# A change to a kernel

A Trainium2 kernel in raw Bass. Each change is traced through the code before it is run; then its result is given, and at the end why.

## The inputs

From the reference program:

~~~python
kernel_name = 'mk_adj_ffn_d1_adj_r2_be3e5a'
~~~

The reference program's inputs, by name, type and shape:

~~~text
x: float32 [3327, 256]
adj: float32 [3327, 3327]
L0_gnn_Wks: float32 [8, 256, 64]
L0_gnn_Wqs: float32 [8, 256, 64]
L0_gnn_Wvs: float32 [8, 256, 64]
L0_gnn_Wo: float32 [8, 64, 256]
L0_ffn_gw1: float32 [256, 128]
L0_ffn_gb1: float32 [128]
L0_ffn_gw2: float32 [128, 8]
L0_ffn_gb2: float32 [8]
L0_ffn_we1: float32 [8, 256, 512]
L0_ffn_be1: float32 [8, 512]
L0_ffn_we2: float32 [8, 512, 256]
L0_ffn_be2: float32 [8, 256]
~~~

## The kernel

This version passes the check below. Parts that the changes do not touch are left out, as marked.

~~~python
from contextlib import ExitStack
import concourse.bass as bass
from concourse import mybir
F32 = mybir.dt.float32
F16 = mybir.dt.float16
BF16 = mybir.dt.bfloat16
I32 = mybir.dt.int32
ALU = mybir.AluOpType
ACT = mybir.ActivationFunctionType
AX = mybir.AxisListType.X
P = 128
NODES = 3327
TILES = -(-NODES // P)
CHUNKS = TILES // 2
N = TILES * P
C = 2 * P
D = 256
KT = D // P
H, DK = 8, 64
PAIRS = H // 2
EPS = 1e-5
MASKED = 1e16
VW = 2 * DK + 1
E, HID = 8, 512
MT = HID // P
TOP = 2
BLOCKS = TOP * TILES + E
DEPTH = 4
assert BLOCKS % DEPTH == 0
TABLE = {"upper": P, "rows": P, "blocks": BLOCKS, "multiples": TILES, "uses": TOP * TILES, "row": 1, "spare": 1}
TABLES = sum(TABLE.values())
AT = H * DK // P
HI, LO = 0, 1
LOADS = ((0, 5), (5, 10), (10, CHUNKS))
GROUPS = [4, 3, 3, 3, 3, 3, 3, 4]
FIRST = [sum(GROUPS[:g]) for g in range(len(GROUPS))]
NG = len(GROUPS)
assert sum(GROUPS) == TILES and NG % 2 == 0
MAXCOLS = 512
MAXBLOCKS = -(-N // MAXCOLS)
PIECE = 2 * N // H
WITH_GROUP = {6: (2, range(0, 1)), 7: (2, range(1, 3)), 8: (2, range(3, 5)), 1: (1, range(5, 7)),
              2: (1, range(7, 9)), 3: (1, range(9, 11)), 4: (1, range(11, 13)), 5: (1, range(13, 14))}
assert 2 * MAXBLOCKS == 14
POOL_GROUPS = (3,)
DVE_GROUPS = tuple(g for g in range(NG) if g not in POOL_GROUPS)
RING = 2 * MAXBLOCKS + 2
assert RING % 2 == 0
def by_twos(eng, body):
    with eng.Fori(0, CHUNKS // 2) as two:
        for i in range(2):
            body(two * 2 + i, i)
class Normalise:
    def __init__(self, sems, turned_in, src, stats, xT, half, small, rows_stored=None):
        self.s, self.turned_in, self.src, self.stats, self.xT = sems, turned_in, src, stats, xT
        self.xn, self.rows = half
# ... lines 57 to 59 left out
    def moments_of(self, v, loaded):
        s, work, std, stats = self.s, self.work, self.std, self.stats
        for (first, end), sem in loaded:
# ... lines 63 to 68 left out
        v.tensor_tensor(work[:, 1, :], m0, m1, ALU.add).then_inc(s["chain"], 1)
        v.tensor_tensor(work[:, 2, :], m0, m1, ALU.subtract).then_inc(s["chain"], 1)
        v.tensor_tensor(work[:, 3, :], q0, q1, ALU.add).then_inc(s["chain"], 1)
        v.wait_ge(s["chain"], 3)
        v.tensor_scalar(self.moments[:, :], work[:, 1, :], 0.5, None, ALU.mult).then_inc(s["chain"], 1)
        v.tensor_tensor(work[:, 4, :], work[:, 2, :], work[:, 2, :], ALU.mult).then_inc(s["chain"], 1)
        v.tensor_scalar(work[:, 0, :], work[:, 3, :], 1.0 / D, EPS, ALU.mult, ALU.add).then_inc(s["chain"], 1)
        v.wait_ge(s["chain"], 6)
        v.tensor_scalar(work[:, 1, :], work[:, 4, :], 0.25, None, ALU.mult).then_inc(s["chain"], 1)
        v.wait_ge(s["chain"], 7)
        v.tensor_tensor(work[:, 0, :], work[:, 0, :], work[:, 1, :], ALU.add).then_inc(s["moments"], 1)
# ... lines 80 to 94 left out
    def centre(self, v, c, i):
        v.wait_ge(self.s["xl"], c + 1)
        for u in range(2):
            v.tensor_scalar(self.xn[:, i, u, :], self.src[:, c * 2 + u, :], self.moments[:, bass.ds(c * 2 + u, 1)],
                            self.rstd[:, bass.ds(c * 2 + u, 1)], ALU.subtract, ALU.mult).then_inc(self.s["xn"], 1)
    def high(self, a, c, i):
        a.wait_ge(self.s["xn"], c * 2 + 2)
        a.wait_ge(self.turned_in[i], (c - i) * 8 + 16)
        if self.rows_stored:
            a.wait_ge(self.rows_stored[i], (c - i) * 8 + 16)
        a.activation(self.xh[:, i], self.xn[:, i], ACT.Copy).then_inc(self.s["xh"], 1)
    def low(self, v, c, i):
        v.wait_ge(self.s["xh"], c + 1)
        v.tensor_tensor(self.xl[:, i], self.xn[:, i], self.xh[:, i], ALU.subtract).then_inc(self.s["xl"], 1)
    def turn(self, sp, c, i):
        sp.wait_ge(self.s["xl"], c + 3)
# ... lines 111 to 115 left out
    def wait_turned(self, pe, c, i):
        pe.wait_ge(self.turned_in[i], (c - i) * 8 + 32)
def over_ahead(eng, prepare, use):
    for c in range(2):
        prepare(c, c)
# ... lines 121 to 127 left out
def project(nc, x, adj, w_qk, w_v, eye, q_dram, K, K2, V, spare):
    with ExitStack() as ctx:
        def sb(name, shape, dt):
            return ctx.enter_context(nc.sbuf_tensor(name, shape, dt))
        def ps(name, shape, dt):
            return ctx.enter_context(nc.psum_tensor(name, shape, dt))
        def sem(name):
            return ctx.enter_context(nc.semaphore(name))
# ... lines 136 to 159 left out
        stored = [[sem(f"{what}_stored{half}") for what in ("q_hi", "q_lo", "k_hi", "k_lo")] for half in range(2)]
# ... lines 161 to 163 left out
        def _(sp):
            for (first, end), loaded in zip(LOADS, x_loaded):
                tiles = slice(2 * first, 2 * end)
                sp.dma_start(x_all[:, tiles, :], x.rearrange("(t p) d -> p t d", p=P)[:, tiles, :]).then_inc(loaded, 16)
            sp.dma_start(wqk32, w_qk).then_inc(w_loaded, 16)
            sp.dma_start(wv32, w_v).then_inc(w_loaded, 16)
            for half in range(2):
                for done in stored[half]:
                    sp.sem_inc(done, 16)
            def store_chunk(c):
                for half in range(2):
                    pairs, heads = slice(half * 2, half * 2 + 2), slice(half * 4, half * 4 + 4)
                    sp.wait_ge(qk_free, c * PAIRS + half * 2 + 4)
                    for part in (HI, LO):
                        sp.dma_start(q_dram[part, pairs, :, c, :].rearrange("a d n -> d a n"),
                                     qk[0:DK, part, pairs, :]).then_inc(stored[half][part], 16)
                        sp.dma_start(K[part * DK:(part + 1) * DK, heads, bass.ds(c * C, C)],
                                     qk[DK:P, part, pairs, :].rearrange("d p (a n) -> d (p a) n", a=2)).then_inc(stored[half][2 + part], 16)
            normal.begin(sp)
            over_ahead(sp, lambda c, i: normal.turn(sp, c, i), lambda c, i: store_chunk(c))
            sp.wait_ge(norm["xn"], TILES)
            for c in range(H):
                sp.dma_start(spare[:, c * PIECE:(c + 1) * PIECE], adj[c]).then_inc(adj_in, 16)
            for half in range(2):
                for done in stored[half]:
                    sp.wait_ge(done, 16 * (1 + CHUNKS))
            sp.wait_ge(adj_in, 16 * H)
        @block.gpsimd
        def _(g):
            g.memset(K2[:, :, :], 0.0).then_inc(consts, 1)
            g.wait_ge(consts, 1)
            g.memset(K2[DK:DK + 1, :, :], 1.0).then_inc(consts, 1)
            g.wait_ge(consts, 2)
            g.memset(V[:, :, :, DK:DK + 1], 1.0).then_inc(consts, 1)
            g.wait_ge(consts, 3)
            g.wait_ge(w_hi, 1)
            g.tensor_tensor(wqk[:, LO], wqk32, wqk[:, HI], ALU.subtract).then_inc(w_lo, 1)
            g.tensor_tensor(wv[:, LO], wv32, wv[:, HI], ALU.subtract).then_inc(w_lo, 1)
        @block.vector
        def _(v):
            v.wait_ge(w_loaded, 32)
            v.tensor_scalar(wqk32[:, :, :, 0:DK], wqk32[:, :, :, 0:DK], DK ** -0.5, None, ALU.mult).then_inc(split_in, 1)
            normal.moments_of(v, list(zip(LOADS, x_loaded)))
            v.sem_inc(qk_free, 2)
            v.sem_inc(v_free, 2)
            def normalise(c, i):
                normal.centre(v, c, i)
                normal.low(v, c, i)
            def low_halves(c, i):
                for pair in range(PAIRS):
                    v.wait_ge(qk_hi, c * PAIRS + pair + 1)
                    v.tensor_tensor(qk[:, LO, pair, :], qk_ps[:, pair % 2, :], qk[:, HI, pair, :],
                                    ALU.subtract).then_inc(qk_free, 1)
                for u in range(2):
                    v.wait_ge(v_hi, c * 2 + u + 1)
                    v.tensor_tensor(V[:, c * 2 + u, :, DK + 1:VW],
                                    v_ps[:, u, :].rearrange("p (h d) -> p h d", h=H),
                                    V[:, c * 2 + u, :, 0:DK], ALU.subtract).then_inc(v_free, 1)
            over_ahead(v, normalise, low_halves)
        @block.scalar
        def _(a):
            a.wait_ge(split_in, 1)
            a.activation(wqk[:, HI], wqk32, ACT.Copy)
            a.activation(wv[:, HI], wv32, ACT.Copy).then_inc(w_hi, 1)
            normal.deviation(a)
            def high_halves(c, i):
                for pair in range(PAIRS):
                    a.wait_ge(qk_done, c * PAIRS + pair + 1)
                    for done in stored[pair // 2]:
                        a.wait_ge(done, 16 * (c + 1))
                    a.activation(qk[:, HI, pair, :], qk_ps[:, pair % 2, :], ACT.Copy).then_inc(qk_hi, 1)
                for u in range(2):
                    a.wait_ge(v_done, c * 2 + u + 1)
                    a.activation(V[:, c * 2 + u, :, 0:DK],
                                 v_ps[:, u, :].rearrange("p (h d) -> p h d", h=H), ACT.Copy).then_inc(v_hi, 1)
            over_ahead(a, lambda c, i: normal.high(a, c, i), high_halves)
        @block.tensor
        def _(pe):
            pe.wait_ge(w_lo, 2)
            def project_chunk(c, i):
                normal.wait_turned(pe, c, i)
                for pair in range(PAIRS):
                    pe.wait_ge(qk_free, c * PAIRS + pair + 1)
                    for i in range(2):
                        for n, (wp, xp, k) in enumerate((wp, xp, k) for k in range(KT)
                                                        for wp, xp in ((HI, HI), (HI, LO), (LO, HI))):
                            last = pe.matmul(qk_ps[:, pair % 2, i * C:(i + 1) * C], wqk[:, wp, k, 2 * pair + i, :],
                                             xT[:, bass.ds(c * 2, 2), xp, k, :],
                                             start=(n == 0), stop=(n == 3 * KT - 1))
                    last.then_inc(qk_done, 1)
                for u in range(2):
                    pe.wait_ge(v_free, c * 2 + u + 1)
                    for n, (wp, xp, k) in enumerate((wp, xp, k) for k in range(KT)
                                                    for wp, xp in ((HI, HI), (LO, HI), (HI, LO))):
                        last = pe.matmul(v_ps[:, u, :], xT[:, c * 2 + u, xp, k, :],
                                         wv[:, wp, k, :], start=(n == 0), stop=(n == 3 * KT - 1))
                    last.then_inc(v_done, 1)
            by_twos(pe, project_chunk)
            project_chunk(CHUNKS - 1, 0)
def attend(nc, adj, adj_t, eye, q_dram, K, K2, V, spare, att_dram):
    with ExitStack() as ctx:
        def sb(name, shape, dt):
            return ctx.enter_context(nc.sbuf_tensor(name, shape, dt))
        def ps(name, shape, dt):
            return ctx.enter_context(nc.psum_tensor(name, shape, dt))
        def sem(name):
            return ctx.enter_context(nc.semaphore(name))
        masks = [sb("mask0", [P, 2, 2 * N], BF16)[:, :, :],
                 spare[:, :].bitcast(BF16).rearrange("p (a n) -> p a n", a=2)]
        Q = sb("Q", [P, 2, H, C], F16)
        Q2 = sb("Q2", [P, 2, C], F16)
        prob = sb("prob", [P, 2, 4 * C], F32)
        prob_hl = sb("prob_hl", [P, 2, 2, 4 * C], F16)
        stage = sb("stage", [P, 2, PIECE], F32)
        out_sb = sb("out_sb", [P, 2, 2, VW], F32)
        att = sb("att", [P, 2, 2 * DK], F32)
        inv = sb("inv", [P, 2, 2], F32)
# ... lines 281 to 283 left out
        ident = sb("ident16", [P, P], F16)
        identb = sb("identb", [P, P], BF16)
        diag = sb("diag", [P, P], BF16)
        lift = sb("lift", [P, 1], F32)
        scores = ps("scores", [P, 2, 4 * C], F32)
        ring = ps("ring", [P, 2, MAXCOLS], F32)
        outp = ps("outp", [P, 2, 2, C], F32)
        eye_in, q_in, q2_in, k2_in = sem("eye_in"), sem("q_in"), [sem("q2_in0"), sem("q2_in1")], [sem("k2_in0"), sem("k2_in1")]
        const_v, const_a, const_p = sem("const_v"), sem("const_a"), sem("const_p")
        stage_in, piece_done = sem("stage_in"), sem("piece_done")
        turned_in = [sem(f"turned_in{i}") for i in range(H // 2)]
        diag_done = sem("diag_done")
        ring_full, ring_free = sem("ring_full"), sem("ring_free")
        rowmax_done, neg_done, row_done = sem("rowmax_done"), sem("neg_done"), sem("row_done")
        scores_done, probs_done, used = sem("scores_done"), sem("probs_done"), sem("used")
        lo_done, pool_lo_done = sem("lo_done"), sem("pool_lo_done")
        out_copied, inv_done, att_done, att_sum, stored = (sem("out_copied"), sem("inv_done"), sem("att_done"),
                                                           sem("att_sum"), sem("stored"))
        block = ctx.enter_context(nc.Block())
        def over_pairs(eng, pair_of_steps):
            def chunk(c, parity, last):
                with eng.Fori(0, PAIRS - 1) as pair:
                    pair_of_steps(c * H + pair * 2, c, pair, parity, parity, last)
                pair_of_steps(c * H + 2 * (PAIRS - 1), c, PAIRS - 1, parity, None if last else 1 - parity, last)
            with eng.Fori(0, CHUNKS // 2) as two:
                chunk(two * 2, 0, False)
                chunk(two * 2 + 1, 1, False)
            chunk(CHUNKS - 1, 0, True)
        def wait_low_half(eng, s, g):
            groups, done = (POOL_GROUPS, pool_lo_done) if g in POOL_GROUPS else (DVE_GROUPS, lo_done)
            eng.wait_ge(done, s * len(groups) + groups.index(g) + 3)
        @block.sync
        def _(sp):
            sp.dma_start(prob[:, 0, 0:P], eye).then_inc(eye_in, 16)
            def load_stage(s):
                sp.dma_start(stage[:, 0, :], adj[s]).then_inc(stage_in, 16)
                sp.dma_start(stage[:, 1, :], adj_t[s]).then_inc(stage_in, 16)
            def load_q(c, parity):
                for half in range(2):
                    sp.dma_start(Q[half * DK:(half + 1) * DK, parity].rearrange("d (a b) n -> d a (b n)", b=2),
                                 q_dram[HI, :, :, c, :].rearrange("a d n -> d a n")).then_inc(q_in, 16)
            def load_q2(u, pair, c):
                sp.dma_start(Q2[0:DK, u, :], q_dram[LO, pair, :, c, u * C:(u + 1) * C]).then_inc(q2_in[u], 16)
            def load_k2(u, pair):
                sp.dma_start(K2[0:DK, u, :], K[0:DK, pair * 2 + u, :]).then_inc(k2_in[u], 16)
            load_q(0, 0)
            sp.wait_ge(const_v, 1)
            load_k2(0, 0)
            load_q2(0, 0, 0)
            for i in range(H // 2):
                sp.wait_ge(piece_done, 2 * (i + 1))
                sp.dma_start(spare[:, 2 * i * PIECE:2 * (i + 1) * PIECE].rearrange("p (k n) -> p k n", k=2),
                             adj_t[2 * i:2 * i + 2].rearrange("k p n -> p k n")).then_inc(turned_in[i], 16)
            load_stage(H)
            def pair_of_steps(step, c, pair, parity, nxt, last):
                for u in range(2):
                    s = step + u
                    final = last and nxt is None and u == 1
                    if not final:
                        sp.wait_ge(scores_done, s * NG + 1)
                        if u == 0:
                            load_k2(1, pair)
                            load_q2(1, pair, c)
                        elif nxt is None or nxt != parity:
                            load_k2(0, 0)
                            load_q2(0, 0, c + 1)
                        else:
                            load_k2(0, pair + 1)
                            load_q2(0, pair + 1, c)
                    if not last:
                        sp.wait_ge(piece_done, (s + H + 1) * 2)
                        load_stage(s + H + 1)
                    if isinstance(pair, int) and u == 0 and not last:
                        load_q(c + 1, 1 - parity)
                sp.wait_ge(att_done, step + 4)
                sp.dma_start(att_dram[c, :, :, bass.ds(pair * 2 * DK, 2 * DK)], att[:, :, :]).then_inc(stored, 16)
            sp.sem_inc(stored, 16)
            over_pairs(sp, pair_of_steps)
            sp.wait_ge(stored, 16 + 16 * CHUNKS * PAIRS)
            sp.wait_ge(stage_in, 32 * ((CHUNKS - 1) * H + 1))
        @block.gpsimd
        def _(g):
            g.memset(neg[:, :, :], 0.0).then_inc(const_p, 1)
            g.memset(lift[:, :], -MASKED).then_inc(const_p, 1)
            def low_half(s, group):
                cols, i = GROUPS[group] * C, group % 2
                g.wait_ge(probs_done, s * NG + group + 3)
                g.tensor_tensor(prob_hl[:, i, LO, 0:cols], prob[:, i, 0:cols], prob_hl[:, i, HI, 0:cols],
                                ALU.subtract).then_inc(pool_lo_done, 1)
            def pair_of_steps(step, c, pair, parity, nxt, last):
                for u in range(2):
                    s = step + u
                    for group in POOL_GROUPS:
                        low_half(s, group)
                    o = out_sb[:, u]
                    g.wait_ge(out_copied, s + 3)
                    g.wait_ge(stored, (s - u) * 8 + 16)
                    g.tensor_tensor(o[:, :, 0:DK], o[:, :, 0:DK], o[:, :, DK + 1:VW], ALU.add).then_inc(att_sum, 1)
                    g.wait_ge(att_sum, s + 1)
                    g.wait_ge(inv_done, s + 1)
                    g.tensor_tensor(att[:, :, u * DK:(u + 1) * DK], o[:, :, 0:DK],
                                    inv[:, u, :].unsqueeze(2).to_broadcast([P, 2, DK]), ALU.mult).then_inc(att_done, 1)
            g.sem_inc(att_done, 2)
            g.sem_inc(pool_lo_done, 2)
            over_pairs(g, pair_of_steps)
        @block.vector
        def _(v):
            v.memset(Q2[:, :, :], 0.0).then_inc(const_v, 1)
            v.wait_ge(eye_in, 16)
            v.tensor_scalar(diag[:, :], prob[:, 0, 0:P], -1.0, 1e38, ALU.add, ALU.mult).then_inc(const_v, 1)
            v.sem_inc(lo_done, 2)
            def block_max(n, parity, b):
                tile, kb = divmod(b, MAXBLOCKS)
                cols = min(MAXCOLS, N - kb * MAXCOLS)
                v.wait_ge(ring_full, n * RING + b + 1)
                v.nop(nofuse=True)
                r = ring[:, b % 2, 0:cols]
                v.tensor_tensor_reduce(r, r, masks[parity][:, 0, bass.ds(tile * N + kb * MAXCOLS, cols)], 1.0, -3e38,
                                       ALU.add, ALU.max, blockmax[:, tile, kb:kb + 1]).then_inc(ring_free, 1)
            def row_max(n):
                v.wait_ge(ring_free, (n + 1) * 2 * MAXBLOCKS)
                v.tensor_reduce(rowmax[:, :], blockmax[:, :, :], AX, ALU.max).then_inc(rowmax_done, 1)
                v.wait_ge(rowmax_done, n + 1)
                v.tensor_scalar(neg[:, :, DK:DK + 1], rowmax[:, :].unsqueeze(2), -1.0, None, ALU.mult).then_inc(neg_done, 1)
            def low_half(s, g):
                n = s * NG + g
                cols = GROUPS[g] * C
                v.wait_ge(probs_done, n + 3)
                v.tensor_tensor(prob_hl[:, g % 2, LO, 0:cols], prob[:, g % 2, 0:cols], prob_hl[:, g % 2, HI, 0:cols],
                                ALU.subtract).then_inc(lo_done, 1)
            def invert(s, u):
                v.wait_ge(out_copied, s + 3)
                v.reciprocal(inv[:, u, :], out_sb[:, u, :, DK]).then_inc(inv_done, 1)
            def raise_diagonal(m):
                v.tensor_tensor(m, m, diag[:, :], ALU.max).then_inc(diag_done, 1)
            def mend(c, parity, block, pieces=(H, 2 * H - 1, 2 * H)):
                if block == 0:
                    v.wait_ge(piece_done, c * 2 * H + pieces[0])
                    raise_diagonal(masks[parity][:, 0, bass.ds(c * 2 * P, P)])
                    v.wait_ge(diag_done, c * 4 + 1)
                elif block == MAXBLOCKS:
                    v.wait_ge(piece_done, c * 2 * H + pieces[1])
                    raise_diagonal(masks[parity][:, 0, bass.ds(N + (c * 2 + 1) * P, P)])
                    v.wait_ge(diag_done, c * 4 + 2)
                elif block == 2 * MAXBLOCKS - 1:
                    v.wait_ge(piece_done, c * 2 * H + pieces[2])
                    for tile in range(2):
                        raise_diagonal(masks[parity][:, 1, bass.ds((c * 2 + tile) * C + tile * P, P)])
            v.wait_ge(const_v, 2)
            v.wait_ge(const_p, 1)
            for b in range(2 * MAXBLOCKS):
                mend(0, 0, b, (H // 2, H, H + H // 2))
                block_max(0, 0, b)
            row_max(0)
            for g in (6, 7, 8):
                for b in WITH_GROUP[g][1]:
                    block_max(1, 0, b)
            low_half(0, 0)
            def pair_of_steps(step, c, pair, parity, nxt, last):
                for u in range(2):
                    s = step + u
                    more = u == 0 or nxt is not None
                    for g in range(1, NG + 1):
                        ahead, blocks = WITH_GROUP.get(g, (0, ()))
                        there = nxt is not None or ahead + u < 2
                        beyond = there and ahead + u >= 2 and nxt != parity
                        for b in blocks if there else ():
                            if beyond and (ahead + u) % 2 == 0:
                                mend(c + 1, nxt, b)
                            block_max(s + ahead, nxt if beyond else parity, b)
                        if g == 5 and more:
                            row_max(s + 1)
                        if g in DVE_GROUPS:
                            low_half(s, g)
                        elif g == NG and more:
                            low_half(s + 1, 0)
                    invert(s, u)
            over_pairs(v, pair_of_steps)
        @block.scalar
        def _(a):
            a.wait_ge(eye_in, 16)
            a.activation(ident[:, :], prob[:, 0, 0:P], ACT.Copy)
            a.activation(identb[:, :], prob[:, 0, 0:P], ACT.Copy).then_inc(const_a, 1)
            a.wait_ge(const_p, 2)
            def mask_piece(n, k, parity, turned):
                a.wait_ge(stage_in, 32 * (n + 1 - H))
                a.activation(masks[parity][:, turned, bass.ds(k * PIECE, PIECE)], stage[:, turned, :],
                             ACT.Identity, bias=lift[:, 0:1], scale=MASKED).then_inc(piece_done, 1)
            def row_copy(n, u):
                for tile in range(2):
                    a.wait_ge(ring_full, n * RING + 2 * MAXBLOCKS + tile + 1)
                    a.activation(Q2[DK:P, u, tile * P:(tile + 1) * P], ring[DK:P, tile, 0:P],
                                 ACT.Copy).then_inc(row_done, 1)
            def exponents(s, g):
                n = s * NG + g
                cols = GROUPS[g] * C
                a.wait_ge(scores_done, n + 2)
                wait_low_half(a, *((s, g - 2) if g > 1 else (s - 1, g - 2 + NG)))
                a.activation(prob[:, g % 2, 0:cols], scores[:, g % 2, 0:cols], ACT.Exp)
                a.wait_ge(used, n + 1)
                a.activation(prob_hl[:, g % 2, HI, 0:cols], scores[:, g % 2, 0:cols], ACT.Exp).then_inc(probs_done, 1)
            def copy_out(s, u):
                a.wait_ge(used, s * NG + NG + 2)
                a.wait_ge(att_done, s + 1)
                a.activation(out_sb[:, u, :, :], outp[:, u, :, 0:VW], ACT.Copy).then_inc(out_copied, 1)
            for turned in range(2):
                for i in range(H // 2):
                    if turned:
                        a.wait_ge(turned_in[i], 16)
                    at = slice(2 * i * PIECE, 2 * (i + 1) * PIECE)
                    a.activation(masks[0][:, turned, at], spare[:, at], ACT.Identity, bias=lift[:, 0:1],
                                 scale=MASKED).then_inc(piece_done, 2)
            a.wait_ge(piece_done, 2 * H)
            a.sem_inc(row_done, 2)
            a.sem_inc(probs_done, 2)
            a.sem_inc(out_copied, 2)
            a.wait_ge(const_v, 1)
            row_copy(0, 0)
            exponents(0, 0)
            def pair_of_steps(step, c, pair, parity, nxt, last):
                for u in range(2):
                    s = step + u
                    more = u == 0 or nxt is not None
                    for g in range(1, NG):
                        if g == 6 and more:
                            row_copy(s + 1, 1 - u)
                        exponents(s, g)
                        if g in (1, 3) and not last:
                            mask_piece(s + H, pair * 2 + u, 1 - parity, g // 2)
                    if more:
                        exponents(s + 1, 0)
                    copy_out(s, u)
            over_pairs(a, pair_of_steps)
        @block.tensor
        def _(pe):
            def max_block(n, h, parity, b):
                tile, kb = divmod(b, MAXBLOCKS)
                cols = min(MAXCOLS, N - kb * MAXCOLS)
                if b < 2:
                    pe.wait_ge(row_done, n * 2 + b + 1)
                else:
                    pe.wait_ge(ring_free, n * 2 * MAXBLOCKS + b - 1)
                pe.matmul(ring[:, b % 2, 0:cols], Q[:, parity, h, tile * P:(tile + 1) * P],
                          K[:, h, kb * MAXCOLS:kb * MAXCOLS + cols], start=True, stop=True).then_inc(ring_full, 1)
            def row_turn(n):
                pe.wait_ge(neg_done, n + 1)
                for tile in range(2):
                    pe.wait_ge(ring_free, (n + 1) * 2 * MAXBLOCKS + tile - 1)
                    pe.matmul(ring[:, tile, 0:P], neg[:, tile, :], ident[:, :],
                              start=True, stop=True).then_inc(ring_full, 1)
            def score(s, u, h, parity, g, i):
                n, t = s * NG + g, FIRST[g] + i
                if i == 0:
                    pe.wait_ge(probs_done, n + 1)
                if i == 0 and g == 0:
                    pe.wait_ge(row_done, s * 2 + 4)
                    pe.wait_ge(q2_in[u], 8 * (s - u) + 16)
                    pe.wait_ge(k2_in[u], 8 * (s - u) + 16)
                o = scores[:, g % 2, i * C:(i + 1) * C]
                pe.matmul(o, K[:, h, t * P:(t + 1) * P], Q[:, parity, h, :], start=True, stop=False)
                pe.matmul(o, K2[:, u, t * P:(t + 1) * P], Q2[:, u, :], start=False, stop=False)
                last = pe.matmul(o, identb[:, :], masks[parity][:, 1, t * C:(t + 1) * C], start=False, stop=True)
                if i == GROUPS[g] - 1:
                    last.then_inc(scores_done, 1)
            def weigh(s, u, h, g, i):
                n, t = s * NG + g, FIRST[g] + i
                if i == 0:
                    wait_low_half(pe, s, g)
                if i == 0 and g == 0:
                    pe.wait_ge(out_copied, s + 1)
                for tile in range(2):
                    at = slice(i * C + tile * P, i * C + (tile + 1) * P)
                    pe.matmul(outp[:, u, tile, 0:VW], prob_hl[:, g % 2, HI, at], V[:, t, h, :],
                              start=(t == 0 and tile == 0), stop=False, skip_group_check=True)
                    last = pe.matmul(outp[:, u, tile, 0:DK + 1], prob_hl[:, g % 2, LO, at], V[:, t, h, 0:DK + 1],
                                     start=False, stop=(t == TILES - 1), skip_group_check=True)
                if i == GROUPS[g] - 1:
                    last.then_inc(used, 1)
            pe.sem_inc(scores_done, 1)
            pe.sem_inc(used, 2)
            pe.wait_ge(const_a, 1)
            pe.wait_ge(q_in, 32)
            for b in range(2 * MAXBLOCKS):
                max_block(0, 0, 0, b)
            row_turn(0)
            for g in (6, 7, 8):
                for b in WITH_GROUP[g][1]:
                    max_block(1, 1, 0, b)
                for i in range(GROUPS[g - 7]) if g > 6 else ():
                    score(0, 0, 0, 0, g - 7, i)
            def pair_of_steps(step, c, pair, parity, nxt, last):
                def the_step(ahead):
                    if ahead < 2:
                        return step + ahead, ahead, pair * 2 + ahead, parity
                    if nxt is None:
                        return None
                    return step + ahead, ahead % 2, (ahead - 2 if nxt != parity else pair * 2 + ahead), nxt
                for u in range(2):
                    s, _, h, _ = the_step(u)
                    for g in range(1, NG + 1):
                        ahead, blocks = WITH_GROUP.get(g, (0, ()))
                        other = the_step(u + ahead)
                        if g == 6 and the_step(u + 1):
                            row_turn(s + 1)
                        def max_blocks():
                            for b in blocks if other else ():
                                if b == 0 and ahead + u == 2 and nxt != parity:
                                    pe.wait_ge(q_in, 32 * (c + 2))
                                max_block(other[0], other[2], other[3], b)
                        if g != 6:
                            max_blocks()
                        scored = the_step(u + (g + 1) // NG)
                        for i in range(GROUPS[(g + 1) % NG]) if scored else ():
                            score(scored[0], scored[1], scored[2], scored[3], (g + 1) % NG, i)
                        if g == 6:
                            max_blocks()
                        for i in range(GROUPS[g - 1]):
                            weigh(s, u, h, g - 1, i)
            pe.wait_ge(piece_done, 2 * H)
            over_pairs(pe, pair_of_steps)
def mix(nc, x, att_dram, xn_dram, y_dram, table_values, w_o, gw1, gb1, gw2, gb2, we1, be1, we2, be2, eye, before, out):
    with ExitStack() as ctx:
        def sb(name, shape, dt):
            return ctx.enter_context(nc.sbuf_tensor(name, shape, dt))
        def ps(name, shape, dt):
            return ctx.enter_context(nc.psum_tensor(name, shape, dt))
        def sem(name):
            return ctx.enter_context(nc.semaphore(name))
# ... lines 612 to 631 left out
        att = sb("att_in", [P, 2, AT * P], F32)
# ... lines 633 to 700 left out
        stage_in, att_in = [sem("stage_in0"), sem("stage_in1")], [sem("att_in0"), sem("att_in1")]
# ... lines 702 to 714 left out
        turned, turned_copied, biased_done, summed = sem("turned"), sem("turned_copied"), sem("biased_done"), sem("summed")
        both, stored = sem("both"), sem("out_stored")
# ... lines 717 to 724 left out
        def load_experts(engine, n, count):
            return [engine.value_load(experts_i[0:1, bass.ds(n + k, 1)], min_val=0, max_val=E - 1) for k in range(count)]
# ... lines 727 to 737 left out
        def _(sp):
            sp.dma_start(small32[:, 0:AT * D].rearrange("p (k n) -> p k n", k=AT), w_o).then_inc(small_in, 16)
            sp.dma_start(small32[:, AT * D:AT * D + KT * P].rearrange("p (k n) -> p k n", k=KT), gw1).then_inc(small_in, 16)
            sp.dma_start(small32[:, AT * D + KT * P:], gw2).then_inc(small_in, 16)
            sp.dma_start(eye32[:, :], eye).then_inc(small_in, 16)
            for u in range(2):
                sp.dma_start(att[:, u, :], att_dram[0, :, u, :]).then_inc(att_in[u], 16)
            sp.dma_start(x1[:, :, :], x.rearrange("(t p) d -> p t d", p=P)).then_inc(x_in, 16)
            sp.dma_start(tables[:, :], table_values).then_inc(tables_in, 16)
            sp.dma_start(gb1_sb[:, :], gb1).then_inc(const_in, 16)
            sp.dma_start(gb2_sb[:, :], gb2.to_broadcast([P, E])).then_inc(const_in, 16)
            sp.dma_start(be1_sb[:, :, :], be1).then_inc(const_in, 16)
            sp.dma_start(be2_sb[:, :, :].rearrange("p e d -> p (e d)"), be2.to_broadcast([P, E * D])).then_inc(const_in, 16)
            sp.dma_start(before_sb[:, :, :].rearrange("p e d -> p (e d)"), before.to_broadcast([P, E * E])).then_inc(const_in, 16)
            with sp.Fori(1, CHUNKS) as c:
                for u in range(2):
                    sp.wait_ge(att_lo, c * 2 + u - 1)
                    sp.dma_start(att[:, u, :], att_dram[c, :, u, :]).then_inc(att_in[u], 16)
            sp.wait_ge(zeroed, 1)
            sp.dma_start(xn_dram[N:N + P].rearrange("p (a n) -> p a n", a=2),
                         zeros[:, :].unsqueeze(1).to_broadcast([P, 2, D])).then_inc(spare_set, 16)
            for i in range(2):
                sp.sem_inc(rows_stored[i], 16)
            normal.begin(sp)
            def store_rows(c, i):
                normal.turn(sp, c, i)
                sp.dma_start(xn_dram[bass.ds(c * C, C)].rearrange("(u p) n -> p u n", p=P),
                             rows[:, i].rearrange("p u a d -> p u (a d)")).then_inc(rows_stored[i], 16)
            by_twos(sp, store_rows)
            store_rows(CHUNKS - 1, 0)
            sp.wait_ge(rows_stored[0], 16 * (2 + CHUNKS // 2))
            sp.wait_ge(rows_stored[1], 16 * (1 + CHUNKS // 2))
            sp.wait_ge(spare_set, 16)
            sp.wait_ge(all_stored, 1)
            def load_y(c, i):
                sp.wait_ge(summed, c + 1)
                for k in range(TOP):
                    sp.dma_start(y_back[:, i, k], y_dram[bass.ds(c * C + k * N, C)].rearrange("(u p) d -> p u d", p=P)).then_inc(y_in[i], 16)
            def store_sum(c, i):
                sp.wait_ge(summed, c + 3)
                sp.dma_start(out[bass.ds(c * C, C)].rearrange("(u p) d -> p u d", p=P),
                             x1[:, bass.ds(c * 2, 2), :]).then_inc(stored, 16)
            def last_pass(c, i):
                load_y(c + 1, 1 - i)
                store_sum(c, i)
            load_y(0, 0)
            by_twos(sp, last_pass)
            store_sum(CHUNKS - 1, 0)
            sp.wait_ge(stored, 16 * CHUNKS)
# ... lines 787 to 818 left out
            def take(n, u):
                g.tensor_copy(source[u][:, :], source_i[:, bass.ds(n, 1)]).then_inc(index_set, 1)
# ... lines 821 to 854 left out
        def _(v):
# ... lines 856 to 889 left out
            def over_experts(row):
                return row.unsqueeze(2).to_broadcast([P, TILES, E])
# ... lines 892 to 949 left out
            USES = TOP * TILES
# ... lines 951 to 976 left out
            def low_half(n, u):
                v.wait_ge(hid_hi, n + 1)
                v.tensor_tensor(hid_hl[:, u, LO, :], hid[:, u, :], hid_hl[:, u, HI, :], ALU.subtract).then_inc(hid_lo, 1)
            def weigh(n, u, e):
                i = u % 2
                v.wait_ge(y_done, n + 3)
                v.tensor_tensor(biased[:, i, :], y_ps[:, i, 0:D], be2_sb[:, e, :], ALU.add).then_inc(biased_done, 1)
                v.wait_ge(biased_done, n + 3)
                if not isinstance(n, int) or n >= DEPTH:
                    v.wait_ge(y_stored[u], (n - u) * (16 // DEPTH))
                v.tensor_scalar(y[u], biased[:, i, :], block_weight[:, bass.ds(n, 1)], None, ALU.mult).then_inc(y_ready, 1)
# ... lines 988 to 1065 left out
        def _(pe):
            TERMS = ((HI, HI), (LO, HI), (HI, LO))
# ... lines 1068 to 1153 left out
                def there(ahead):
                    return not isinstance(n, int) or n + ahead < BLOCKS
# ... lines 1156 to 1167 left out
def gat_moe(nc, x, adj, adj_t, w_qk, w_v, w_o, gw1, gb1, gw2, gb2, we1, be1, we2, be2, eye, before, table_values, out):
    q_dram = nc.dram_tensor("q_dram", [2, PAIRS, DK, CHUNKS, 2 * C], F16, kind="Internal").ap()
    att_dram = nc.dram_tensor("att_dram", [CHUNKS, P, 2, H * DK], F32, kind="Internal").ap()
    with (nc.sbuf_tensor("K", [P, H, N], F16) as K, nc.sbuf_tensor("K2", [P, 2, N], F16) as K2,
          nc.sbuf_tensor("V", [P, TILES, H, VW], F16) as V, nc.sbuf_tensor("spare", [P, 2 * N], F32) as spare):
        project(nc, x, adj, w_qk, w_v, eye, q_dram, K, K2, V, spare)
        attend(nc, adj, adj_t, eye, q_dram, K, K2, V, spare, att_dram)
    xn_dram = nc.dram_tensor("xn_dram", [N + P, 2 * D], F16, kind="Internal").ap()
    y_dram = nc.dram_tensor("y_dram", [TOP * N + BLOCKS * P, D], F32, kind="Internal").ap()
    mix(nc, x, att_dram, xn_dram, y_dram, table_values, w_o, gw1, gb1, gw2, gb2, we1, be1, we2, be2, eye, before, out)
def kernel(**inputs):
# ... lines 1179 to 1211 left out
    for name, a in arrays.items():
        a = np.ascontiguousarray(a)
        feeds[f"in_{name}"] = a
        args.append(nc.dram_tensor(f"in_{name}", a.shape, mybir.dt.from_np(a.dtype), kind="ExternalInput").ap())
    out = nc.dram_tensor("out", (N, D), F32, kind="ExternalOutput").ap()
# ... lines 1217 to 1221 left out
~~~

## The check

Each version is built for the chip and then run in the instruction-level simulator with its race detector on. The run must end, and the outputs must be finite and agree with the reference within bounds. A version can fail by a data race, a semaphore race, a deadlock, NaN or inf, wrong values, a read of memory that it has not written, or a refusal by the build. The simulator fills memory that was never written with NaN and refuses most reads of bytes that still belong to an earlier tile. The race detector takes semaphore waits and drains, with what follows from them, as order. Queue order serves between TensorE's matmuls and transposes, except in the row-tile case below; on another engine it does not order a compute instruction's write after an earlier compute instruction's read, whatever the distance. It also counts as data races, when nothing orders them, two engines on one PSUM bank and 32-partition quadrant, reads included; two matmuls from different row tiles of one tiling mode into one bank and quadrant; and two Pool instructions in which different Q7 cores both read or both write the same 16 partitions, the cores being counted from each operand's start partition. A wait on an engine's compute instruction covers its earlier compute instructions. Most reads of SBUF or PSUM bytes last written under another tensor's name are refused, padding included.

## Change 1, to the kernel above

~~~diff
--- before.py
+++ after.py
@@ -32,18 +32,18 @@
 AT = H * DK // P
 HI, LO = 0, 1
 LOADS = ((0, 5), (5, 10), (10, CHUNKS))
-GROUPS = [4, 3, 3, 3, 3, 3, 3, 4]
+GROUPS = [3, 3, 3, 3, 3, 3, 3, 3, 2]
 FIRST = [sum(GROUPS[:g]) for g in range(len(GROUPS))]
 NG = len(GROUPS)
-assert sum(GROUPS) == TILES and NG % 2 == 0
+GCOLS = max(GROUPS) * C
+PROBS = 3
+assert sum(GROUPS) == TILES and NG % 2 == 1 and NG % PROBS == 0
 MAXCOLS = 512
 MAXBLOCKS = -(-N // MAXCOLS)
 PIECE = 2 * N // H
-WITH_GROUP = {6: (2, range(0, 1)), 7: (2, range(1, 3)), 8: (2, range(3, 5)), 1: (1, range(5, 7)),
-              2: (1, range(7, 9)), 3: (1, range(9, 11)), 4: (1, range(11, 13)), 5: (1, range(13, 14))}
+WITH_GROUP = {6: (2, range(0, 1)), 7: (2, range(1, 3)), 8: (2, range(3, 5)), 9: (2, range(5, 6)), 1: (1, range(6, 8)),
+              2: (1, range(8, 10)), 3: (1, range(10, 12)), 4: (1, range(12, 13)), 5: (1, range(13, 14))}
 assert 2 * MAXBLOCKS == 14
-POOL_GROUPS = (3,)
-DVE_GROUPS = tuple(g for g in range(NG) if g not in POOL_GROUPS)
 RING = 2 * MAXBLOCKS + 2
 assert RING % 2 == 0
 def by_twos(eng, body):
@@ -272,8 +272,8 @@
                  spare[:, :].bitcast(BF16).rearrange("p (a n) -> p a n", a=2)]
         Q = sb("Q", [P, 2, H, C], F16)
         Q2 = sb("Q2", [P, 2, C], F16)
-        prob = sb("prob", [P, 2, 4 * C], F32)
-        prob_hl = sb("prob_hl", [P, 2, 2, 4 * C], F16)
+        prob = sb("prob", [P, PROBS, GCOLS], F32)
+        prob_hl = sb("prob_hl", [P, PROBS, 2, GCOLS], F16)
         stage = sb("stage", [P, 2, PIECE], F32)
         out_sb = sb("out_sb", [P, 2, 2, VW], F32)
         att = sb("att", [P, 2, 2 * DK], F32)
@@ -284,7 +284,6 @@
         ident = sb("ident16", [P, P], F16)
         identb = sb("identb", [P, P], BF16)
         diag = sb("diag", [P, P], BF16)
-        lift = sb("lift", [P, 1], F32)
         scores = ps("scores", [P, 2, 4 * C], F32)
         ring = ps("ring", [P, 2, MAXCOLS], F32)
         outp = ps("outp", [P, 2, 2, C], F32)
@@ -296,7 +295,7 @@
         ring_full, ring_free = sem("ring_full"), sem("ring_free")
         rowmax_done, neg_done, row_done = sem("rowmax_done"), sem("neg_done"), sem("row_done")
         scores_done, probs_done, used = sem("scores_done"), sem("probs_done"), sem("used")
-        lo_done, pool_lo_done = sem("lo_done"), sem("pool_lo_done")
+        lo_done = sem("lo_done")
         out_copied, inv_done, att_done, att_sum, stored = (sem("out_copied"), sem("inv_done"), sem("att_done"),
                                                            sem("att_sum"), sem("stored"))
         block = ctx.enter_context(nc.Block())
@@ -309,9 +308,6 @@
                 chunk(two * 2, 0, False)
                 chunk(two * 2 + 1, 1, False)
             chunk(CHUNKS - 1, 0, True)
-        def wait_low_half(eng, s, g):
-            groups, done = (POOL_GROUPS, pool_lo_done) if g in POOL_GROUPS else (DVE_GROUPS, lo_done)
-            eng.wait_ge(done, s * len(groups) + groups.index(g) + 3)
         @block.sync
         def _(sp):
             sp.dma_start(prob[:, 0, 0:P], eye).then_inc(eye_in, 16)
@@ -364,34 +360,40 @@
         @block.gpsimd
         def _(g):
             g.memset(neg[:, :, :], 0.0).then_inc(const_p, 1)
-            g.memset(lift[:, :], -MASKED).then_inc(const_p, 1)
+            g.memset(out_sb[:, :, :, :], 1.0).then_inc(const_p, 1)
             def low_half(s, group):
-                cols, i = GROUPS[group] * C, group % 2
+                cols, i = GROUPS[group] * C, group % PROBS
                 g.wait_ge(probs_done, s * NG + group + 3)
                 g.tensor_tensor(prob_hl[:, i, LO, 0:cols], prob[:, i, 0:cols], prob_hl[:, i, HI, 0:cols],
-                                ALU.subtract).then_inc(pool_lo_done, 1)
+                                ALU.subtract).then_inc(lo_done, 1)
+            def finish(s, u, stores):
+                o = out_sb[:, u]
+                g.wait_ge(out_copied, s + 3)
+                if stores is not None:
+                    g.wait_ge(stored, stores)
+                g.tensor_tensor(o[:, :, 0:DK], o[:, :, 0:DK], o[:, :, DK + 1:VW], ALU.add).then_inc(att_sum, 1)
+                g.wait_ge(att_sum, s + 2)
+                g.wait_ge(inv_done, s + 2)
+                g.tensor_tensor(att[:, :, u * DK:(u + 1) * DK], o[:, :, 0:DK],
+                                inv[:, u, :].unsqueeze(2).to_broadcast([P, 2, DK]), ALU.mult).then_inc(att_done, 1)
             def pair_of_steps(step, c, pair, parity, nxt, last):
                 for u in range(2):
-                    s = step + u
-                    for group in POOL_GROUPS:
-                        low_half(s, group)
-                    o = out_sb[:, u]
-                    g.wait_ge(out_copied, s + 3)
-                    g.wait_ge(stored, (s - u) * 8 + 16)
-                    g.tensor_tensor(o[:, :, 0:DK], o[:, :, 0:DK], o[:, :, DK + 1:VW], ALU.add).then_inc(att_sum, 1)
-                    g.wait_ge(att_sum, s + 1)
-                    g.wait_ge(inv_done, s + 1)
-                    g.tensor_tensor(att[:, :, u * DK:(u + 1) * DK], o[:, :, 0:DK],
-                                    inv[:, u, :].unsqueeze(2).to_broadcast([P, 2, DK]), ALU.mult).then_inc(att_done, 1)
-            g.sem_inc(att_done, 2)
-            g.sem_inc(pool_lo_done, 2)
+                    for group in range(NG):
+                        low_half(step + u, group)
+                        if group == 2 and u == 0:
+                            finish(step - 1, 1, None)
+                        elif group == 2:
+                            finish(step, 0, step * 8 + 16)
+            g.wait_ge(const_p, 2)
+            g.sem_inc(att_done, 1)
+            g.sem_inc(lo_done, PROBS)
             over_pairs(g, pair_of_steps)
+            finish(CHUNKS * H - 1, 1, None)
         @block.vector
         def _(v):
             v.memset(Q2[:, :, :], 0.0).then_inc(const_v, 1)
             v.wait_ge(eye_in, 16)
             v.tensor_scalar(diag[:, :], prob[:, 0, 0:P], -1.0, 1e38, ALU.add, ALU.mult).then_inc(const_v, 1)
-            v.sem_inc(lo_done, 2)
             def block_max(n, parity, b):
                 tile, kb = divmod(b, MAXBLOCKS)
                 cols = min(MAXCOLS, N - kb * MAXCOLS)
@@ -405,15 +407,13 @@
                 v.tensor_reduce(rowmax[:, :], blockmax[:, :, :], AX, ALU.max).then_inc(rowmax_done, 1)
                 v.wait_ge(rowmax_done, n + 1)
                 v.tensor_scalar(neg[:, :, DK:DK + 1], rowmax[:, :].unsqueeze(2), -1.0, None, ALU.mult).then_inc(neg_done, 1)
-            def low_half(s, g):
-                n = s * NG + g
-                cols = GROUPS[g] * C
-                v.wait_ge(probs_done, n + 3)
-                v.tensor_tensor(prob_hl[:, g % 2, LO, 0:cols], prob[:, g % 2, 0:cols], prob_hl[:, g % 2, HI, 0:cols],
-                                ALU.subtract).then_inc(lo_done, 1)
             def invert(s, u):
                 v.wait_ge(out_copied, s + 3)
                 v.reciprocal(inv[:, u, :], out_sb[:, u, :, DK]).then_inc(inv_done, 1)
+            def mask_piece(n, k, parity, turned):
+                v.wait_ge(stage_in, 32 * (n + 1 - H))
+                v.tensor_scalar(masks[parity][:, turned, bass.ds(k * PIECE, PIECE)], stage[:, turned, :],
+                                MASKED, -MASKED, ALU.mult, ALU.add).then_inc(piece_done, 1)
             def raise_diagonal(m):
                 v.tensor_tensor(m, m, diag[:, :], ALU.max).then_inc(diag_done, 1)
             def mend(c, parity, block, pieces=(H, 2 * H - 1, 2 * H)):
@@ -430,15 +430,14 @@
                     for tile in range(2):
                         raise_diagonal(masks[parity][:, 1, bass.ds((c * 2 + tile) * C + tile * P, P)])
             v.wait_ge(const_v, 2)
-            v.wait_ge(const_p, 1)
+            v.wait_ge(const_p, 2)
             for b in range(2 * MAXBLOCKS):
                 mend(0, 0, b, (H // 2, H, H + H // 2))
                 block_max(0, 0, b)
             row_max(0)
-            for g in (6, 7, 8):
+            for g in (6, 7, 8, 9):
                 for b in WITH_GROUP[g][1]:
                     block_max(1, 0, b)
-            low_half(0, 0)
             def pair_of_steps(step, c, pair, parity, nxt, last):
                 for u in range(2):
                     s = step + u
@@ -447,43 +446,39 @@
                         ahead, blocks = WITH_GROUP.get(g, (0, ()))
                         there = nxt is not None or ahead + u < 2
                         beyond = there and ahead + u >= 2 and nxt != parity
+                        if g in (1, 3) and not last:
+                            mask_piece(s + H, pair * 2 + u, 1 - parity, g // 2)
                         for b in blocks if there else ():
                             if beyond and (ahead + u) % 2 == 0:
                                 mend(c + 1, nxt, b)
                             block_max(s + ahead, nxt if beyond else parity, b)
                         if g == 5 and more:
                             row_max(s + 1)
-                        if g in DVE_GROUPS:
-                            low_half(s, g)
-                        elif g == NG and more:
-                            low_half(s + 1, 0)
-                    invert(s, u)
+                        if g == 3:
+                            invert(s - 1, 1 - u)
             over_pairs(v, pair_of_steps)
+            invert(CHUNKS * H - 1, 1)
         @block.scalar
         def _(a):
             a.wait_ge(eye_in, 16)
             a.activation(ident[:, :], prob[:, 0, 0:P], ACT.Copy)
             a.activation(identb[:, :], prob[:, 0, 0:P], ACT.Copy).then_inc(const_a, 1)
-            a.wait_ge(const_p, 2)
-            def mask_piece(n, k, parity, turned):
-                a.wait_ge(stage_in, 32 * (n + 1 - H))
-                a.activation(masks[parity][:, turned, bass.ds(k * PIECE, PIECE)], stage[:, turned, :],
-                             ACT.Identity, bias=lift[:, 0:1], scale=MASKED).then_inc(piece_done, 1)
             def row_copy(n, u):
                 for tile in range(2):
                     a.wait_ge(ring_full, n * RING + 2 * MAXBLOCKS + tile + 1)
                     a.activation(Q2[DK:P, u, tile * P:(tile + 1) * P], ring[DK:P, tile, 0:P],
                                  ACT.Copy).then_inc(row_done, 1)
-            def exponents(s, g):
+            def exponents(s, u, g):
                 n = s * NG + g
                 cols = GROUPS[g] * C
+                there = scores[:, (u + g) % 2, 0:cols]
                 a.wait_ge(scores_done, n + 2)
-                wait_low_half(a, *((s, g - 2) if g > 1 else (s - 1, g - 2 + NG)))
-                a.activation(prob[:, g % 2, 0:cols], scores[:, g % 2, 0:cols], ACT.Exp)
+                a.wait_ge(lo_done, n + 1)
+                a.activation(prob[:, g % PROBS, 0:cols], there, ACT.Exp)
                 a.wait_ge(used, n + 1)
-                a.activation(prob_hl[:, g % 2, HI, 0:cols], scores[:, g % 2, 0:cols], ACT.Exp).then_inc(probs_done, 1)
+                a.activation(prob_hl[:, g % PROBS, HI, 0:cols], there, ACT.Exp).then_inc(probs_done, 1)
             def copy_out(s, u):
-                a.wait_ge(used, s * NG + NG + 2)
+                a.wait_ge(used, s * NG + NG + PROBS)
                 a.wait_ge(att_done, s + 1)
                 a.activation(out_sb[:, u, :, :], outp[:, u, :, 0:VW], ACT.Copy).then_inc(out_copied, 1)
             for turned in range(2):
@@ -491,7 +486,7 @@
                     if turned:
                         a.wait_ge(turned_in[i], 16)
                     at = slice(2 * i * PIECE, 2 * (i + 1) * PIECE)
-                    a.activation(masks[0][:, turned, at], spare[:, at], ACT.Identity, bias=lift[:, 0:1],
+                    a.activation(masks[0][:, turned, at], spare[:, at], ACT.Copy, bias=-MASKED,
                                  scale=MASKED).then_inc(piece_done, 2)
             a.wait_ge(piece_done, 2 * H)
             a.sem_inc(row_done, 2)
@@ -499,19 +494,19 @@
             a.sem_inc(out_copied, 2)
             a.wait_ge(const_v, 1)
             row_copy(0, 0)
-            exponents(0, 0)
+            exponents(0, 0, 0)
+            exponents(0, 0, 1)
             def pair_of_steps(step, c, pair, parity, nxt, last):
                 for u in range(2):
                     s = step + u
                     more = u == 0 or nxt is not None
-                    for g in range(1, NG):
-                        if g == 6 and more:
+                    for g in range(2, NG):
+                        if g == 7 and more:
                             row_copy(s + 1, 1 - u)
-                        exponents(s, g)
-                        if g in (1, 3) and not last:
-                            mask_piece(s + H, pair * 2 + u, 1 - parity, g // 2)
+                        exponents(s, u, g)
                     if more:
-                        exponents(s + 1, 0)
+                        exponents(s + 1, 1 - u, 0)
+                        exponents(s + 1, 1 - u, 1)
                     copy_out(s, u)
             over_pairs(a, pair_of_steps)
         @block.tensor
@@ -539,7 +534,7 @@
                     pe.wait_ge(row_done, s * 2 + 4)
                     pe.wait_ge(q2_in[u], 8 * (s - u) + 16)
                     pe.wait_ge(k2_in[u], 8 * (s - u) + 16)
-                o = scores[:, g % 2, i * C:(i + 1) * C]
+                o = scores[:, (u + g) % 2, i * C:(i + 1) * C]
                 pe.matmul(o, K[:, h, t * P:(t + 1) * P], Q[:, parity, h, :], start=True, stop=False)
                 pe.matmul(o, K2[:, u, t * P:(t + 1) * P], Q2[:, u, :], start=False, stop=False)
                 last = pe.matmul(o, identb[:, :], masks[parity][:, 1, t * C:(t + 1) * C], start=False, stop=True)
@@ -548,25 +543,25 @@
             def weigh(s, u, h, g, i):
                 n, t = s * NG + g, FIRST[g] + i
                 if i == 0:
-                    wait_low_half(pe, s, g)
+                    pe.wait_ge(lo_done, n + PROBS + 1)
                 if i == 0 and g == 0:
                     pe.wait_ge(out_copied, s + 1)
                 for tile in range(2):
                     at = slice(i * C + tile * P, i * C + (tile + 1) * P)
-                    pe.matmul(outp[:, u, tile, 0:VW], prob_hl[:, g % 2, HI, at], V[:, t, h, :],
+                    pe.matmul(outp[:, u, tile, 0:VW], prob_hl[:, g % PROBS, HI, at], V[:, t, h, :],
                               start=(t == 0 and tile == 0), stop=False, skip_group_check=True)
-                    last = pe.matmul(outp[:, u, tile, 0:DK + 1], prob_hl[:, g % 2, LO, at], V[:, t, h, 0:DK + 1],
+                    last = pe.matmul(outp[:, u, tile, 0:DK + 1], prob_hl[:, g % PROBS, LO, at], V[:, t, h, 0:DK + 1],
                                      start=False, stop=(t == TILES - 1), skip_group_check=True)
                 if i == GROUPS[g] - 1:
                     last.then_inc(used, 1)
             pe.sem_inc(scores_done, 1)
-            pe.sem_inc(used, 2)
+            pe.sem_inc(used, PROBS)
             pe.wait_ge(const_a, 1)
             pe.wait_ge(q_in, 32)
             for b in range(2 * MAXBLOCKS):
                 max_block(0, 0, 0, b)
             row_turn(0)
-            for g in (6, 7, 8):
+            for g in (6, 7, 8, 9):
                 for b in WITH_GROUP[g][1]:
                     max_block(1, 1, 0, b)
                 for i in range(GROUPS[g - 7]) if g > 6 else ():
@@ -592,9 +587,9 @@
                                 max_block(other[0], other[2], other[3], b)
                         if g != 6:
                             max_blocks()
-                        scored = the_step(u + (g + 1) // NG)
-                        for i in range(GROUPS[(g + 1) % NG]) if scored else ():
-                            score(scored[0], scored[1], scored[2], scored[3], (g + 1) % NG, i)
+                        scored = the_step(u + (g + 2) // NG)
+                        for i in range(GROUPS[(g + 2) % NG]) if scored else ():
+                            score(scored[0], scored[1], scored[2], scored[3], (g + 2) % NG, i)
                         if g == 6:
                             max_blocks()
                         for i in range(GROUPS[g - 1]):
~~~

### Trace

1. The diff, hunk by hunk.
- Header: `GROUPS` becomes eight 3s and a 2, NG = 9, `GCOLS` = 768, `PROBS` = 3; `WITH_GROUP` gets an entry 9; the Pool/DVE split goes.
- Allocations: `prob`, `prob_hl` have three slots; `lift` and `pool_lo_done` go; `wait_low_half` goes.
- Pool: a memset of `out_sb`; all low halves; `finish` delayed by one step; initial `att_done` 1, `lo_done` 3.
- Vector: takes `mask_piece`, drops low halves, `invert` delayed to g == 3 of the next step.
- Scalar: `Copy` with immediates for the first masks; two exponents ahead; `scores` slot (u+g)%2; the `const_p` wait goes.
- PE: scores three groups ahead, `used` starts at 3, `lo_done` waits.

2. Shapes. 8*3+2 = 26 = TILES. A `scores` slot is 4*256*4 = 4096 B, two banks; 768 columns use 3072 B. Scores 4 banks, ring 2, outp 2: eight. The third score block starts exactly at the second bank. Each matmul output stays within one bank.

3. Slot parity. n = 9s+g and step is even, so n%2 = (u+g)%2, which is what both `score` and `exponents` index. n%3 = g%3 because 9%3 = 0. Do adjacent steps collide? n=8 uses scores slot 0, n=9 (u=1, g=0) slot 1, prob slots 2 and 0. They rotate correctly.

4. SBUF in bytes per partition, since growth is 2 KiB. K 53248, K2 13312, V 53664, spare 26624: 146848. mask0 26624, Q 8192, Q2 1024: 182688. prob 9216, prob_hl 9216: 201120. stage 6656, out_sb 2064, att 1024, inv 16: 210880. ident, identb, diag 768: 211648. The left-out lines 281 to 283 hold neg, blockmax, rowmax; from their uses about 512+56+8, giving about 212224. The Trainium skill (SBUF) gives 224 KiB less 16 KiB of scratch, about 208 KiB. It fits by some 600 B; small padding does not consume that, though the declarations are unseen.

5. Low-half ring. Pool adds 3, then one per group, so low(k) brings `lo_done` to k+4. `a.wait_ge(lo_done, n + 1)` means low(n-3), the last reader of the prob slot. `pe.wait_ge(lo_done, n + PROBS + 1)` means low(n). `used` starts at 3: `a.wait_ge(used, n + 1)` means weigh(n-3), last reader of the prob_hl slot. Pool writes LO after `probs_done` n+3, that is exp(n), which waited for that same weigh. First trip n=0: 1 ≤ 3 both times. n=3: low(0), weigh(0). Last n=935: `copy_out` waits `used` 103*9+12 = 939 = 3+936. Exact.

6. Scores. `probs_done` starts at 2; score(n) waits n+1, meaning exp(n-2), the last reader of that PSUM slot. exp(n) waits `scores_done` n+2, with start 1. PE and scalar are never together in one bank.

7. Score sequence. Prologue g=7,8,9 issues groups 0,1,2. In the loop g=1 issues 3, g=6 issues 8, g=7..9 issue 0,1,2 of step u+1 since (g+2)//9 = 1. At the last step `the_step(2)` is None, and scalar's `more` is false too. Scalar: 0 and 1 in the prologue, 2..8 in the loop, then 0 and 1 of s+1. Counts match.

8. Max blocks: 0 | 1,2 | 3,4 | 5 | 6,7 | 8,9 | 10,11 | 12 | 13: all 14 once. Vector and PE iterate the same table, prologue included. `row_max(s+1)` at g=5 follows block 13; `row_turn(s+1)` at PE g=6 follows it. Row copy moves to scalar g=7, before exp(s,7). Does PE wait too early? At g=6 it needs exp(s,6) for score 8, which scalar issues first, then row_done for block 0. That exp needs weigh(s,3), issued at PE g=4.

9. Delayed finish, first trip. `invert(-1, 1)` waits `out_copied` 2, the scalar's initial value. It reads out_sb[:,1,:,64]; who wrote it? The Pool memset, ordered by `v.wait_ge(const_p, 2)`. `finish(-1,1,None)` waits att_sum 1 and inv_done 1, brings att_done to 2. finish(k) gives k+3. `copy_out(s)` waits s+1, finish(s-2): s=0 gives 1, which Pool adds only after `g.wait_ge(const_p, 2)`, so the memset is ordered before the scalar write although the scalar no longer waits for const_p. s=1 needs finish(-1).

10. Stores. SP waits `att_done` step+4, finish(step+1). `finish(step, 0, step*8+16)` waits for the previous pair's store; finish(step+1,1) comes after it on Pool, so both att halves are free. Rewriting `inv[:, u]` in invert(s) follows copy_out(s), which followed finish(s-2). Last: step 102, wait 106 = 103+3, from the trailing `finish(103,1)`, which waits inv_done 105, supplied by the trailing `invert`. All closed.

11. Could the delay make a cycle? SP stalls after pair p until Pool's group 2 of step+2. Vector reaches g=3 there only after two mask pieces needing stage s+H; SP issued that stage in u=1 before the stall. Step+2's K2[0], Q2[0] were also loaded before. K2[1] is needed at PE g=7, later than invert at g=3. PE's max blocks at g=3 need weigh(s,1) and exp(s,2); low 0,1 precede finish on Pool, and exp(s,2) needs only copy_out(s-1), which needs finish(s-3). No loop closes.

12. Mask writes on Vector, first piece. `masks[1]` is spare. Scalar's last reads of spare are only covered to 12 by mend's waits. Does anything cover 16? block_max(1,0,0) waits ring_full 17, whose PE matmul waits row_done 3, which scalar gives after `a.wait_ge(piece_done, 2 * H)`. That also orders scalar's piece_done increments before Vector's, so no threshold is ambiguous.

13. Mask WAR in later chunks. Turned 0: Vector reads in block_max of chunk c-1, and queue order would not serve; `v.wait_ge(ring_free, ...)` in row_max covers all of them. Turned 1: PE scores of the previous step are issued by PE g=6; Vector waits ring_full of later matmuls before g=3. The stage slot reload waits piece_done (s+H+1)*2, both Vector reads.

14. Mask RAW. Mend at block 7 runs at u=1, g=1 and waits the 15th increment, piece 7 turned 0: `mask_piece` precedes the blocks loop at g=1, so no self-deadlock. Block 13 at g=5 waits the 16th, issued at g=3. PE reads the new mask after neg_done, later than those Vector instructions.

15. Operands. tensor_scalar fp32 to bf16: 1*1e16-1e16 = 0, 0 gives -1e16. The Trainium skill (ScalarE: Activation LUTs) gives ACTIVATE as func(scale*in+bias) with immediates allowed; `ACT.Copy, bias=-MASKED` gives the same values. Whether the builder accepts it is not printed. Initial `prob[:, 0]` holding eye: Vector's diag read and scalar's reads are before neg_done and const_a, which reach exp(0,0) through ring_full.

16. Weighing. No failing line found. Residual risks are the `Copy` bias form and the thin SBUF margin. The riskiest new access is Vector's write of `masks[1]` over spare, closed by ring_full through row_done and `a.wait_ge(piece_done, 2 * H)`. The forecast is a pass.

Verdict before the run: it passes the check (chance of passing: 86 in 100).

### Result

The version passed the check. It also gave the right result on a Trainium2 chip.

## Why change 1 passed

A near version deadlocked:

~~~text
DeadlockException: Deadlock detected!
simulate(): machine quiescent with 8 timeline(s) still parked — deadlock:
  Core 0: DVE waits for an instruction of its own.
  The program has branches, so an instruction said to be still to come may never run.
  Core 0: DVE is stuck at I-15319 (FusedRegOps, just before kernel.py:418): piece_done (Sem142) is 30 and must be >= 31. DVE I-2457 (TensorScalarPtr, kernel.py:415) adds 1 on each pass of its loop, and DVE is stuck in that loop at I-15319; 15 more instructions would add to it.
[cut]
~~~

From that version to this one:

~~~diff
--- before.py
+++ after.py
@@ -447,4 +447,6 @@
                         there = nxt is not None or ahead + u < 2
                         beyond = there and ahead + u >= 2 and nxt != parity
+                        if g in (1, 3) and not last:
+                            mask_piece(s + H, pair * 2 + u, 1 - parity, g // 2)
                         for b in blocks if there else ():
                             if beyond and (ahead + u) % 2 == 0:
@@ -453,6 +455,4 @@
                         if g == 5 and more:
                             row_max(s + 1)
-                        if g in (1, 3) and not last:
-                            mask_piece(s + H, pair * 2 + u, 1 - parity, g // 2)
                         if g == 3:
                             invert(s - 1, 1 - u)
~~~

The tightest spot is Vector's wait on its own mask pieces. The new `WITH_GROUP` gives group 1 blocks 6 and 7. Block 7 equals `MAXBLOCKS`, so at the last pair of a chunk, with u = 1, `mend(c + 1, nxt, 7)` waits for `piece_done` to reach (c+1)*16 + 15, which is 31 for c = 0.

Scalar's first mask gives 16. Steps 0 to 6 add two each, making 30. The 31st increment is the turned-0 piece of step 7, issued by Vector in that same group 1. This version calls `mask_piece(s + H, pair * 2 + u, 1 - parity, g // 2)` ahead of `for b in blocks if there else ():`, so 31 is reached before the wait. Block 13 waits for 32 at g = 5, after the turned-1 piece at g = 3.

The near version calls `mask_piece` after the block loop. Its message fits exactly: `piece_done (Sem142) is 30 and must be >= 31`, with `DVE waits for an instruction of its own`. The rule comes from the code and the message: an engine runs its queue in order, so a wait cannot be met by an increment issued behind it on the same engine.

The trace in hindsight. Step 14 decided it: it placed the block 7 mend at u = 1, g = 1, matched it to the 15th increment, and noted that `mask_piece` precedes the block loop. Step 4 rested partly on left-out lines: it guessed that lines 281 to 283 hold `neg`, `blockmax` and `rowmax`, and their sizes; its printed sum of 211648 B recounts correctly. Step 15 left open whether the builder takes `ACT.Copy` with `bias=-MASKED`. The pass settles both doubts: the allocation fits and that form is accepted. Step 16 ranked the write of `masks[1]` over `spare` as riskiest; that order does hold, while the place the near version broke is the one closed in step 14.

To carry over. When work that increments a semaphore moves onto the engine that also waits for it, and a schedule table is shifted as well, count at the chunk boundary whether the last needed increment is issued before the wait in that engine's own program order.
